# A change to a kernel

A Trainium2 kernel in raw Bass. Each change is traced through the code before it is run; then its result is given, and at the end why.

## The inputs

From the reference program:

~~~python
kernel_name = 'mk_hybrid_d2_jaxref_r8_5c1448'
~~~

The reference program's inputs, by name, type and shape:

~~~text
L0_attn_a_hidden_states: float32 [8, 256, 256]
L0_attn_a_q_a_w: float32 [192, 256]
L0_attn_a_q_a_ln_w: float32 [192]
L0_attn_a_q_b_w: float32 [3072, 192]
L0_attn_a_kv_a_w: float32 [128, 256]
L0_attn_a_kv_a_ln_w: float32 [64]
L0_attn_a_kv_b_w: float32 [4096, 64]
L0_attn_a_o_w: float32 [256, 2048]
L0_attn_b_Wq: float32 [256, 2048]
L0_attn_b_Wk: float32 [256, 2048]
L0_attn_b_Wv: float32 [256, 2048]
L0_attn_b_Wa: float32 [256, 16]
L0_attn_b_ba: float32 [16]
L0_attn_b_Wb: float32 [256, 16]
L0_attn_b_bb: float32 [16]
L0_attn_b_Wg: float32 [256, 2048]
L0_attn_b_Wo: float32 [2048, 256]
L0_attn_b_conv_q_w: float32 [2048, 1, 4]
L0_attn_b_conv_q_b: float32 [2048]
L0_attn_b_conv_k_w: float32 [2048, 1, 4]
L0_attn_b_conv_k_b: float32 [2048]
L0_attn_b_conv_v_w: float32 [2048, 1, 4]
L0_attn_b_conv_v_b: float32 [2048]
L0_attn_b_ln_w: float32 [128]
L0_attn_b_ln_b: float32 [128]
L0_ffn_weight: float32 [256, 256]
L0_ffn_bias: float32 [256]
L1_attn_a_Wq_a: float32 [256, 192]
L1_attn_a_q_norm_w: float32 [192]
L1_attn_a_Wq_b: float32 [192, 3072]
L1_attn_a_Wk_rope: float32 [256, 64]
L1_attn_a_Wkv_a: float32 [256, 64]
L1_attn_a_kv_norm_w: float32 [64]
L1_attn_a_Wkv_b: float32 [64, 4096]
L1_attn_a_Wo: float32 [2048, 256]
L1_attn_b_Wq: float32 [256, 256]
L1_attn_b_bq: float32 [256]
L1_attn_b_Wk: float32 [256, 256]
L1_attn_b_bk: float32 [256]
L1_attn_b_Wv: float32 [256, 256]
L1_attn_b_bv: float32 [256]
L1_attn_b_Wo: float32 [256, 256]
L1_attn_b_bo: float32 [256]
L1_ffn_ln1_w: float32 [256]
L1_ffn_ln2_w: float32 [256]
L1_ffn_Wq: float32 [256, 256]
L1_ffn_Wk: float32 [256, 256]
L1_ffn_Wv: float32 [256, 256]
L1_ffn_Wo: float32 [256, 256]
L1_ffn_A: float32 [256, 16]
L1_ffn_B: float32 [16, 1024]
L1_ffn_W_in_base: float32 [1024, 256]
L1_ffn_W_up_base: float32 [1024, 256]
L1_ffn_W_down: float32 [256, 1024]
~~~

## The kernel

This version passes the check below. Parts that the changes do not touch are left out, as marked.

~~~python
import concourse.bass as bass
from concourse import mybir
from collections import namedtuple
from contextlib import ExitStack
F32 = mybir.dt.float32
BF16 = mybir.dt.bfloat16
ALU = mybir.AluOpType
ACT = mybir.ActivationFunctionType
AX = mybir.AxisListType
P = 128
NB = 8
T = 256
# ... lines 13 to 21 left out
        self.per, self.base = per, 0
# ... lines 23 to 28 left out
class Core:
    def __init__(self, ctx, nc, ins):
        def sb(name, shape, dt=F32):
            return ctx.enter_context(nc.sbuf_tensor(name, shape, dt))
# ... lines 33 to 46 left out
        self.banks = ctx.enter_context(nc.psum_tensor("bank", [P, 8, 512], F32))
        self.bank = [self.banks[:, i] for i in range(8)]
# ... lines 49 to 73 left out
        columns = 1
# ... lines 75 to 81 left out
        self.core, self.ctx, self.name, self.prefix = core, ctx, name, prefix
# ... lines 83 to 230 left out
Opening = namedtuple("Opening", [
    "overlay_end", "set_up_pool", "set_up_dve", "xnT_pe", "xnT_act", "ab_pe", "ab_raw_act",
    "ab_act", "ab_dve", "gates_sp", "alpha_sp", "project_pe", "evacuate_act", "taps_dve",
    "sigmoid_act", "silu", "decay_dve", "last_dve", "kk_pe", "nT_dve", "n_pe", "n_act"])
def mla_sublayer(core, g, tern, call, following, opening):
# ... lines 236 to 248 left out
    with ExitStack() as ctx:
        def sb(name, shape, dt=F32):
            return ctx.enter_context(nc.sbuf_tensor(f"{tag}{name}", shape, dt))
# ... lines 252 to 301 left out
        sums = sb("sums", [P, 2, 2, NT])
# ... lines 303 to 312 left out
        b_prep, b_q, b_s, b_pT, b_o, b_y = (core.bank[0], core.bank[1], core.bank[3:5],
# ... lines 314 to 360 left out
        def ternary_copy_act(act, b):
# ... lines 362 to 366 left out
            nc.scalar.copy(ternary_xnT(b)[:].rearrange("p c t -> p (c t)"), ternary_bank(b)[:, :])\
# ... lines 368 to 417 left out
        def query_weights_pe(pe, half):
            pe.wait_ge(g.queries_in, queries_in)
            for c in range(2):
                rows = (P, QL1)[c]
                for j in range(8):
                    h = half * 8 + j
                    last = nc.tensor.matmul(core.bank[1 + 2 * half + c][0:rows, j * CL:(j + 1) * CL],
# ... lines 425 to 427 left out
        def query_weights_dve(dve):
            for half in range(2):
                for c, dst in ((0, wq0), (1, wq1)):
                    rows = (P, QL1)[c]
                    dve.wait_ge(g.wq_in_psum, 4 * call + 2 * half + c + 1)
                    nc.vector.tensor_copy(
                        dst[0:rows, half * 8:half * 8 + 8, 0:CL],
                        core.bank[1 + 2 * half + c][0:rows].rearrange("p (h c) -> p h c", h=8))\
# ... lines 436 to 455 left out
        def output_weights_act(act):
            if after_attention:
                act.wait_ge(tern.weight_step, WEIGHT_STEPS)
            for n, bank in enumerate(OUT_BANKS):
                act.wait_ge(g.w_out_in_psum, 4 * call + n + 1)
                nc.scalar.copy(w_out[:, 2 * n:2 * n + 2].rearrange("p a b -> p (a b)"),
# ... lines 462 to 525 left out
        def prep_early_act(act, it):
# ... lines 527 to 529 left out
            nc.scalar.copy(core.xnT[:].rearrange("p c t -> p (c t)"), b_prep[:, :])\
                .then_inc(core.xnT_ready.sem, 1)
        def prep_lat_act(act, it, tiles):
            for t in tiles:
# ... lines 534 to 537 left out
                nc.scalar.copy(lat[:, t], b_prep[:, 0:LAT]).then_inc(g.lat_ready.sem, 1)
# ... lines 539 to 558 left out
        def prep_late_act(act, it):
            half = (it + 1) % 2
            act.wait_ge(*g.latT_in_psum(it, 1))
            act.wait_ge(*g.scores_in_psum(it, 0))
            nc.scalar.copy(latT[:, half].rearrange("p a t -> p (a t)"), b_prep[:, :])\
                .then_inc(g.latT_ready.sem, 1)
            act.wait_ge(*g.latT_in_psum(it, 2))
            nc.scalar.copy(qT1[0:QL1, half], b_qT1).then_inc(g.latT_ready.sem, 1)
# ... lines 567 to 604 left out
        def abs_act(act, n):
            act.wait_ge(*g.q_in_psum(0, n + 1))
            act.wait_ge(*g.scores_in_psum(0, 2 * n - 2))
            nc.scalar.copy(q[0:CL, n % 2].rearrange("p j t -> p (j t)"), b_q[0:CL, :])\
# ... lines 609 to 620 left out
        def max_dve(dve, n, j):
# ... lines 622 to 624 left out
            for t, cols in enumerate((slice(0, P), slice(P, 3 * P))):
                last = masked_max_dve(core, probs[:, h % AHEAD, cols], b_s[j][:, cols], cols,
                                      nmax[:, h % AHEAD, t:t + 1])
            last.then_inc(g.max_ready.sem, 1)
        def exp_act(act, n, j):
# ... lines 630 to 633 left out
            for t, cols in enumerate((slice(0, P), slice(P, 3 * P))):
                own = probs[:, h % AHEAD, cols]
# ... lines 636 to 653 left out
        def transposed_act(act, n, j):
# ... lines 655 to 658 left out
            nc.scalar.copy(probsT[:, j, lo:hi], b_pT[j][:, lo:hi]).then_inc(g.probsT_ready.sem, 1)
# ... lines 660 to 693 left out
        def project_out_pe(pe, n):
# ... lines 695 to 698 left out
            for t in range(NT):
                last = nc.tensor.matmul(b_y[:, t * D:(t + 1) * D], oT[:, n % 2, t * P:(t + 1) * P],
# ... lines 701 to 703 left out
        def residual_dve(dve, it):
            dve.wait_ge(*g.y_done(it, PAIRS))
            xb = core.x[:, it].rearrange("p t d -> p (t d)")
            nc.vector.tensor_tensor(xb, xb, b_y[:, :], ALU.add).then_inc(core.x_updated.sem, 1)
# ... lines 708 to 710 left out
        with nc.Block() as block:
# ... lines 712 to 876 left out
            def _(act):
# ... lines 878 to 887 left out
                for n in range(PAIRS_ALL + 1):
# ... lines 889 to 904 left out
                    if last_slot == 1:
                        act.wait_ge(*g.lat_in_psum(NB - 2, NT))
                        act.wait_ge(tern.y_in_psum, NB - 2)
                        opening.xnT_act(act, 0, 0)
# ... lines 909 to 979 left out
GROUPS = H // GH
CHUNKS = GROUPS * NT
UNITS = NB * CHUNKS
ALL_GROUPS = NB * GROUPS
LEVELS = 6
STEPS = LEVELS + 2
HALF = P // 2
# ... lines 987 to 990 left out
MINUS_PLUS, PLUS_PLUS, TWICE = 0, HALF, 3 * HALF
class Delta:
    def __init__(self, ctx, core):
# ... lines 994 to 996 left out
        self.ab_raw = sem("ab_raw")
        self.beta_ready = sem("d_beta_ready")
        self.running_ready = sem("d_running_ready")
        self.gates_stored = sem("d_gates_stored")
        self.alpha_in = [sem("d_alpha0_in"), sem("d_alpha1_in")]
        self.running_in = sem("d_running_in")
        self.proj_in_psum, self.proj_out = sem("proj_in_psum"), sem("proj_out")
        self.tap_done, self.sigmoid_ready = sem("tap_done"), sem("sigmoid_ready")
        self.qkv_ready = sem("qkv_ready")
        self.decay_ready, self.last_ready = sem("decay_ready"), sem("d_last_ready")
        self.kk_in_psum, self.nT_ready = sem("kk_in_psum"), sem("nT_ready")
        self.qk_in_psum, self.pT_ready = sem("d_qk_in_psum"), sem("pT_ready")
        self.n_in_psum, self.n_ready = sem("n_in_psum"), sem("n_ready")
        self.v_in_psum, self.v_ready = sem("d_v_in_psum"), sem("d_v_ready")
        self.k_in_psum, self.k_ready = sem("d_k_in_psum"), sem("d_k_ready")
        self.kq_decayed = sem("kq_decayed")
        self.step_in_psum, self.step_out = sem("d_step_in_psum"), sem("d_step_out")
        self.y_in_psum, self.y_ready = sem("dy_in_psum"), sem("dy_ready")
        self.yw_ready = sem("yw_ready")
        self.state_in_psum, self.state_ready = sem("state_in_psum"), sem("state_ready")
        self.ks_in_psum, self.rhs_ready = sem("ks_in_psum"), sem("rhs_ready")
        self.o_in_psum, self.o_stats, self.o_mv = sem("do_in_psum"), sem("o_stats"), sem("o_mv")
        self.o_var, self.o_rstd, self.o_normal = sem("o_var"), sem("o_rstd"), sem("o_normal")
        self.oT_in_psum, self.oT_affine = sem("doT_in_psum"), sem("oT_affine")
        self.og_ready, self.out_done = sem("og_ready"), sem("out_done")
def delta_weights(core, ctx):
    w = Weights(core, ctx, "d", "d_")
    HW = H * P
    w.k, w.q, w.v, w.g = (w.load(n, [P, KC, HW]) for n in ("wk", "wq", "wv", "wg"))
    w.o = w.load("wo", [P, H, D])
    w.a, w.b = w.load("wa", [P, KC, H]), w.load("wb", [P, KC, H])
    w.bias_a, w.bias_b = w.load("ba", [H, 1]), w.load("bb", [1, H])
    w.taps = w.load("taps", [P, 3, H, TAPS])
    w.tap_bias = w.load("tap_bias", [P, 3, H])
    w.ln_w, w.ln_b = w.load("o_w", [P, 1]), w.load("o_b", [P, 1])
    return w
def need(eng, sem, count):
    if count > 0:
        eng.wait_ge(sem, count)
def delta_sublayer(core, mla, tern, w):
    nc, ins = core.nc, core.ins
    with ExitStack() as ctx:
        g = Delta(ctx, core)
        w_k, w_q, w_v, w_g, w_o, w_a, w_b = w.k, w.q, w.v, w.g, w.o, w.a, w.b
        b_a, b_b, taps, tap_bias, o_w, o_b = (w.bias_a, w.bias_b, w.taps, w.tap_bias, w.ln_w,
                                              w.ln_b)
        alpha_d = nc.dram_tensor("d_alpha_rows", (NB, H, T), F32).ap()
        running_d = nc.dram_tensor("d_running_rows", (NB, H, P + 1), F32).ap()
        lay = Overlay(nc)
        alphaT = lay("d_alphaT", [H, T])
        running = lay("d_running", [H, P + 1])
        zeros = lay("d_zeros", [H, P])
        beta = lay("d_beta", [P, 2, NT, H])
        nbeta = lay("d_nbeta", [P, 2, NT, H])
        g_decay = lay("d_g_decay", [P, GH, P + 1])
        raw, sigm = lay("d_raw", [P, 2, 2, T]), lay("d_sigm", [P, 2, 2, T])
        last_w = lay("d_last_w", [P, 2, GH])
        signs = lay("d_signs", [P, 5 * HALF], BF16)
        alpha = [lay("d_alpha0", [P, GH, P])]
        decay = [lay("d_decay0", [P, GH, P + 1])]
        nT0, n0 = [lay("d_nT0", [P, GH, P])], [lay("d_n0", [P, GH, P])]
        kT, qT, vT, gT = ([lay(f"d_{n}0", [P, GH, T])] for n in ("kT", "qT", "vT", "gT"))
        b_proj, b_kk, b_y, b_o, b_qk, b_out = (core.bank[0], core.bank[1], core.bank[4],
                                               core.bank[5], core.bank[6], core.bank[7])
        b_step = core.banks[:, 2:4]
        wide = lambda ap: ap.rearrange("p h t -> p (h t)")
        def ln_at(b):
            return b - 2 if b > 0 else DELTA_AT
        def convolved(G, r):
            if G == 0:
                return (kT, qT, vT)[r // 2][0][:, 2 * (r % 2):2 * (r % 2) + 2]
            return acc[:, r % 3]
        def set_up_pool(pool):
            pool.wait_ge(*mla.v_ready(NB - 2, 1))
            nc.gpsimd.memset(zeros[:], 0.0)
            nc.gpsimd.memset(decay[0][:, :, 0:1], 0.0).then_inc(g.set_up, 1)
        def set_up_dve(dve):
            nc.vector.memset(running[:, 0:1], 1.0)
            for r in range(2):
                rows = slice(r * HALF, (r + 1) * HALF)
                for n, factor in enumerate((-1.0, 1.0, 1.0, 2.0, 2.0)):
                    nc.vector.tensor_scalar(signs[rows, n * HALF:(n + 1) * HALF],
                                            core.ident[rows, rows], factor, None, ALU.mult)
        def xnT_pe(pe, b, rounds):
            pe.wait_ge(*core.ln_out(ln_at(b), NT))
            need(pe, g.proj_out, rounds)
            transpose_tokens_pe(core, b_proj, core.xn, core.ln_out, ln_at(b))\
                .then_inc(core.xnT_in_psum.sem, 1)
        def xnT_act(act, b, rounds):
            act.wait_ge(*core.xnT_in_psum(ln_at(b), 1))
            need(act, g.proj_in_psum, rounds)
            need(act, g.ab_in_psum, b)
            nc.scalar.copy(core.xnT[:].rearrange("p c t -> p (c t)"), b_proj[:, :])\
                .then_inc(core.xnT_ready.sem, 1)
        def ab_pe(pe, b):
            bank = b_qk if b > 0 else b_proj
            if b == 0:
                w.wait(pe)
            pe.wait_ge(*core.xnT_ready(ln_at(b), 1))
            need(pe, g.v_ready, b * CHUNKS - 2)
            need(pe, g.pT_ready, b * CHUNKS - 2)
            for c in range(KC):
                nc.tensor.matmul(bank[0:H, 0:T], w_a[:, c], core.xnT[:, c], start=(c == 0),
                                 stop=(c == KC - 1))
            for t in range(NT):
                out = bank[:, T + t * H:T + (t + 1) * H]
                for c in range(KC):
                    nc.tensor.matmul(out, core.xnT[:, c, t * P:(t + 1) * P], w_b[:, c],
                                     start=(c == 0), stop=False)
                last = nc.tensor.matmul(out, core.ones_row[:, 0:P], b_b[:], start=False, stop=True)
            last.then_inc(g.ab_in_psum, 1)
        def ab_raw_act(act):
            act.wait_ge(g.ab_in_psum, 1)
            nc.scalar.copy(alphaT[:], b_proj[0:H, 0:T])
            nc.scalar.copy(beta[:, 0].rearrange("p t h -> p (t h)"), b_proj[:, T:T + NT * H])\
                .then_inc(g.ab_raw, 1)
        def ab_act(act, b):
            if b == 0:
                w.wait(act)
                act.wait_ge(g.ab_raw, 1)
            else:
                act.wait_ge(g.ab_in_psum, b + 1)
            need(act, g.gates_stored, 32 * b)
            need(act, g.running_ready, b)
            need(act, g.pT_ready, (b - 1) * CHUNKS)
            need(act, g.last_ready, (b - 1) * GROUPS)
            own = beta[:, b % 2].rearrange("p t h -> p (t h)")
            nc.scalar.activation(alphaT[:], b_qk[0:H, 0:T] if b > 0 else alphaT[:], ACT.Sigmoid,
                                 bias=b_a[:])
# ... lines 1126 to 1141 left out
        def alpha_sp(sp, u):
            b, grp, c = u // CHUNKS, (u // 2) % GROUPS, u % 2
# ... lines 1144 to 1168 left out
        def evacuate_act(act, q):
# ... lines 1170 to 1186 left out
            nc.scalar.copy(wide(raw[:, r % 2]), b_proj[:, :]).then_inc(g.proj_out, 1)
# ... lines 1188 to 1237 left out
        def last_dve(dve, u):
            G, h0, c, buf, tok = where(u)
            dve.wait_ge(g.decay_ready, u + 1)
            dve.wait_ge(g.ab_ready, u // CHUNKS + 1)
            need(dve, g.yw_ready, G - 1)
            nc.vector.tensor_tensor(last_w[:, buf], decay[u % 2][:, :, P],
                                    beta[:, (u // CHUNKS) % 2, 0, h0:h0 + GH], ALU.mult)\
# ... lines 1245 to 1254 left out
        def nT_dve(dve, u):
# ... lines 1256 to 1258 left out
            dve.wait_ge(g.beta_ready, u // CHUNKS + 1)
            if u == 1:
                dve.wait_ge(g.set_up, 2)
            need(dve, g.step_in_psum, STEPS * (u - 2) + 1)
            for j in range(GH):
                last = nc.vector.scalar_tensor_tensor(
                    out=nT0[u % 2][:, j], in0=b_kk[:, j * P:(j + 1) * P],
                    scalar=nbeta[:, (u // CHUNKS) % 2, c, h0 + j:h0 + j + 1],
# ... lines 1267 to 1274 left out
        def n_act(act, u):
            act.wait_ge(g.n_in_psum, u + 1)
            need(act, g.step_in_psum, STEPS * (u - 2) + LEVELS + 1)
            nc.scalar.copy(wide(n0[u % 2][:]), b_kk[:, :]).then_inc(g.n_ready, 1)
        def k_pe(pe, u):
            G, h0, c, buf, tok = where(u)
            need(pe, g.n_ready, min(u + 2, UNITS))
# ... lines 1282 to 1285 left out
        def k_act(act, u):
            G = u // 2
            act.wait_ge(g.k_in_psum, G + 1)
            need(act, g.state_in_psum, G)
            nc.scalar.copy(wide(k_tok[:]), b_kk[:, :]).then_inc(g.k_ready, 1)
        opening = Opening(
            lay.next, set_up_pool, set_up_dve, xnT_pe, xnT_act, ab_pe, ab_raw_act, ab_act, ab_dve,
# ... lines 1293 to 1295 left out
        def sb(name, shape, dt=F32):
            return ctx.enter_context(nc.sbuf_tensor(f"d_{name}", shape, dt))
# ... lines 1298 to 1301 left out
        nT0.append(sb("nT1", [P, GH, P]))
        n0.append(sb("n1", [P, GH, P]))
        for halves, name in ((kT, "kT1"), (qT, "qT1"), (vT, "vT1"), (gT, "gT1")):
            halves.append(sb(name, [P, GH, T]))
        pT, v_tok = (sb(n, [P, 2, GH, P]) for n in ("pT", "v_tok"))
        k_tok, kg, qg = (sb(n, [P, GH, P]) for n in ("k_tok", "kg", "qg"))
        power = sb("power", [P, 2, 3 * P])
        corner = sb("corner", [P, 2, P])
        tT = sb("tT", [P, 2, GH, P])
        y, state = sb("y", [P, GH, P]), sb("state", [P, GH, P])
        yw = rhs = sb("yw", [P, GH, P])
        o_st, o_mv = sb("o_st", [P, GH, 6]), sb("o_mv", [P, GH, 2])
        o_var, o_rs = sb("o_var", [P, GH]), sb("o_rs", [P, GH])
        o_n, oT, og = (sb(n, [P, GH, P]) for n in ("o_n", "oT", "og"))
        def v_pe(pe, u):
            G, h0, c, buf, tok = where(u)
            pe.wait_ge(g.qkv_ready, G * CONV + 6)
            need(pe, g.pT_ready, u)
            if u % CHUNKS == CHUNKS - 2 and u + 2 < UNITS:
                pe.wait_ge(g.ab_ready, u // CHUNKS + 2)
            elif u == 0:
                pe.wait_ge(g.ab_ready, 1)
            for j in range(GH):
                last = nc.tensor.transpose(b_qk[:, j * P:(j + 1) * P], vT[buf][:, j, tok],
                                           core.ident[:])
            last.then_inc(g.v_in_psum, 1)
        def v_act(act, u):
            act.wait_ge(g.v_in_psum, u + 1)
            need(act, g.y_in_psum, u - 1)
            need(act, g.rhs_ready, u // 2)
            nc.scalar.copy(wide(v_tok[:, u % 2]), b_qk[:, :]).then_inc(g.v_ready, 1)
        def qk_pe(pe, u):
            G, h0, c, buf, tok = where(u)
            pe.wait_ge(g.qkv_ready, G * CONV + 4)
            pe.wait_ge(g.v_ready, u + 1)
            for j in range(GH):
                last = nc.tensor.matmul(b_qk[:, j * P:(j + 1) * P], kT[buf][:, j, tok],
                                        qT[buf][:, j, tok], start=True, stop=True)
            last.then_inc(g.qk_in_psum, 1)
        def pT_dve(dve, u):
            G, h0, c, buf, tok = where(u)
            dve.wait_ge(g.qk_in_psum, u + 1)
            need(dve, g.o_in_psum, u - 1)
            for j in range(GH):
                last = nc.vector.scalar_tensor_tensor(
                    out=pT[:, u % 2, j], in0=b_qk[:, j * P:(j + 1) * P],
                    scalar=beta[:, (u // CHUNKS) % 2, c, h0 + j:h0 + j + 1],
                    in1=decay[u % 2][:, j, 1:P + 1], op0=ALU.mult, op1=ALU.mult)
            last.then_inc(g.pT_ready, 1)
        def kq_pool(pool, G):
            buf, tok = G % 2, slice(P, T)
            pool.wait_ge(g.running_in, 16 * (G + 1))
            pool.wait_ge(g.qkv_ready, G * CONV + 4)
            need(pool, g.ks_in_psum, G)
            need(pool, g.o_in_psum, 2 * G)
            nc.gpsimd.tensor_tensor(kg[:], kT[buf][:, :, tok], g_decay[:, :, 0:P], ALU.mult)\
                .then_inc(g.kq_decayed, 1)
            nc.gpsimd.tensor_tensor(qg[:], qT[buf][:, :, tok], g_decay[:, :, 1:P + 1], ALU.mult)\
                .then_inc(g.kq_decayed, 1)
        TILES = [(s, r) for r in range(2) for s in range(2)]
        half = lambda i: slice(i * HALF, (i + 1) * HALF)
# ... lines 1363 to 1369 stand in the diff
                            tile_position=(r * HALF, s * HALF), skip_group_check=True)
            def constant(lo, source, start):
                for s, r in TILES:
                    nc.tensor.matmul(lhsT=core.ident_bf[half(r), half(r)],
                                     rhs=signs[half(r), source:source + P], start=start, stop=False,
                                     **tile(s, r, lo, P))
            if l == 0:
                for pair in range(2):
                    constant(pair * P, MINUS_PLUS, pair == 0)
                constant(lo_a, PLUS_PLUS, False)
            elif l < LEVELS - 1:
                constant(lo_a, TWICE, True)
            for pair in range(2):
                lo_v, lo_t, lo_u = pair * P, pair * P + HALF, lo_a + pair * HALF
                def operands(s, r):
                    if l == 0:
                        j = 2 * pair + s
                        return (n0[u % 2][half(r), j, half(r)], nT0[u % 2][half(r), j, half(r)],
                                core.ident[half(r), half(r)])
                    return (power[half(r), s, lo_u:lo_u + HALF], power[half(r), s, lo_v:lo_t],
                            power[half(r), s, lo_t:lo_t + HALF])
                for s, r in TILES:
                    uT, v, t = operands(s, r)
                    if 0 < l < LEVELS - 2:
                        nc.tensor.matmul(lhsT=uT, rhs=power[half(r), s, lo_v:lo_v + P], start=False,
                                         stop=True, **tile(s, r, lo_v, P))
                    elif l == 0:
                        nc.tensor.matmul(lhsT=uT, rhs=v, start=False, stop=True,
                                         **tile(s, r, lo_v, HALF))
                    elif l == LEVELS - 2:
                        nc.tensor.matmul(lhsT=uT, rhs=t, start=False, stop=True,
                                         **tile(s, r, lo_t, HALF))
                    else:
                        last = nc.tensor.matmul(lhsT=uT, rhs=t, start=(pair == 0), stop=True,
                                                **tile(s, r, pair * P + s * HALF, HALF))
                if l == 0:
                    for s, r in TILES:
                        uT, v, t = operands(s, r)
                        nc.tensor.matmul(lhsT=uT, rhs=t, start=False, stop=True,
                                         **tile(s, r, lo_t, HALF))
                if l < LEVELS - 1:
                    for s, r in TILES:
                        uT, v, t = operands(s, r)
                        last = nc.tensor.matmul(lhsT=v, rhs=uT, start=False, stop=True,
                                                **tile(s, r, lo_u, HALF))
            last.then_inc(g.step_in_psum, 1)
        def step_act(act, u, l):
            act.wait_ge(g.step_in_psum, STEPS * u + l + 1)
            if l < LEVELS - 1:
                nc.scalar.copy(power[:], b_step[:, :, 0:3 * P]).then_inc(g.step_out, 1)
                return
            need(act, g.y_in_psum, u - 1)
            for i in range(2):
                heads = tT[half(i), u % 2, :, half(i)].rearrange("p (q s) t -> p s q t", s=2)
                last = nc.scalar.copy(
                    heads, b_step[half(i), :, 0:2 * P].rearrange("p s (q t) -> p s q t", q=2)
                    [:, :, :, half(i)])
            last.then_inc(g.step_out, 1)
        def corner_pe(pe, u):
            pe.wait_ge(g.step_out, STEPS * u + LEVELS)
            for j in range(GH):
                pair, c = j // 2, j % 2
                cols = slice(3 * P + pair * HALF, 3 * P + (pair + 1) * HALF)
                nc.tensor.matmul(b_step[half(c), 0, cols], tT[half(0), u % 2, j, half(0)],
                                 core.ident[half(0), half(0)], start=True, stop=True,
                                 tile_position=(0, c * HALF), skip_group_check=True)
                last = nc.tensor.matmul(b_step[half(c), 1, cols], n0[u % 2][half(1), j, half(0)],
                                        tT[half(1), u % 2, j, half(1)], start=True, stop=True,
                                        tile_position=(HALF, c * HALF), skip_group_check=True)
            last.then_inc(g.step_in_psum, 1)
        def corner_act(act, u):
            act.wait_ge(g.step_in_psum, STEPS * u + LEVELS + 1)
# ... lines 1442 to 1458 stand in the diff
            pe.wait_ge(g.step_out, STEPS * (e + 1))
            if c == 0:
                pe.wait_ge(g.v_ready, e + 1)
            else:
                pe.wait_ge(g.rhs_ready, e // 2 + 1)
            need(pe, g.y_ready, e)
            if e == 0:
                pe.wait_ge(g.set_up, 3)
            for j in range(GH):
                last = nc.tensor.matmul(b_y[:, j * P:(j + 1) * P], tT[:, e % 2, j],
                                        v_tok[:, 0, j] if c == 0 else rhs[:, j],
                                        start=True, stop=True)
            last.then_inc(g.y_in_psum, 1)
        def y_act(act, e):
            act.wait_ge(g.y_in_psum, e + 1)
            need(act, g.o_in_psum, e)
            need(act, g.yw_ready, (e + 1) // 2)
            nc.scalar.copy(wide(y[:]), b_y[:, :]).then_inc(g.y_ready, 1)
        def yw_dve(dve, e):
            G = e // 2
            dve.wait_ge(g.y_ready, e + 1)
            dve.wait_ge(g.last_ready, G + 1)
            need(dve, g.state_in_psum, G)
            for j in range(GH):
                last = nc.vector.tensor_scalar(yw[:, j], y[:, j], last_w[:, G % 2, j:j + 1], None,
                                               ALU.mult)
            last.then_inc(g.yw_ready, 1)
        def state_pe(pe, e):
            G = e // 2
            pe.wait_ge(g.yw_ready, G + 1)
            pe.wait_ge(g.k_ready, G + 1)
            for j in range(GH):
                last = nc.tensor.matmul(b_y[:, j * P:(j + 1) * P], k_tok[:, j], yw[:, j],
                                        start=True, stop=True)
            last.then_inc(g.state_in_psum, 1)
        def state_act(act, e):
            G = e // 2
            act.wait_ge(g.state_in_psum, G + 1)
            need(act, g.ks_in_psum, G)
            need(act, g.o_in_psum, 2 * G)
            nc.scalar.copy(wide(state[:]), b_y[:, :]).then_inc(g.state_ready, 1)
        def ks_pe(pe, e):
            G = e // 2
            pe.wait_ge(g.state_ready, G + 1)
            pe.wait_ge(g.kq_decayed, 2 * G + 2)
            for j in range(GH):
                last = nc.tensor.matmul(b_y[:, j * P:(j + 1) * P], kg[:, j], state[:, j],
                                        start=True, stop=True)
            last.then_inc(g.ks_in_psum, 1)
        def rhs_dve(dve, e):
            G = e // 2
            dve.wait_ge(g.ks_in_psum, G + 1)
            dve.wait_ge(g.v_ready, e + 2)
            need(dve, g.y_in_psum, e)
            nc.vector.tensor_tensor(wide(rhs[:]), wide(v_tok[:, 1]), b_y[:, :], ALU.subtract)\
                .then_inc(g.rhs_ready, 1)
        def o_pe(pe, e):
            G, c = e // 2, e % 2
            pe.wait_ge(g.y_ready, e + 1)
            pe.wait_ge(g.pT_ready, e + 1)
            need(pe, g.oT_affine, e)
# ... lines 1520 to 1559 left out
        def oT_act(act, e):
            act.wait_ge(g.oT_in_psum, e + 1)
            need(act, g.og_ready, e)
            nc.scalar.activation(wide(oT[:]), b_o[:, :], ACT.Identity, scale=o_w[:], bias=o_b[:])\
                .then_inc(g.oT_affine, 1)
        def og_pool(pool, e):
            G, h0, c, buf, tok = where(e)
            pool.wait_ge(g.oT_affine, e + 1)
# ... lines 1568 to 1571 left out
        def out_pe(pe, e):
            G, h0, c, buf, tok = where(e)
            first, final = e % CHUNKS < 2, e % CHUNKS >= CHUNKS - 2
            pe.wait_ge(g.og_ready, e + 1)
            if e % CHUNKS == 0:
                pe.wait_ge(*core.x_updated(e // CHUNKS, 0))
            for j in range(GH):
                last = nc.tensor.matmul(b_out[:, c * D:(c + 1) * D], og[:, j], w_o[:, h0 + j],
                                        start=(e % CHUNKS == 0 and j == 0),
                                        stop=(final and j == GH - 1), skip_group_check=True)
            last.then_inc(g.out_done, 1)
        def residual_dve(dve, b):
            dve.wait_ge(g.out_done, CHUNKS * (b + 1))
            xb = core.x[:, b].rearrange("p t d -> p (t d)")
            nc.vector.tensor_tensor(xb, xb, b_out[:, :], ALU.add).then_inc(core.x_updated.sem, 1)
        def rounds_of(u):
            q = (u // 2 + 1) * RPG + (u % 2) * 4
            return q if q < ALL_GROUPS * RPG else None
        with nc.Block() as block:
            @block.sync
            def _(sp):
                for u in range(UNITS - 1):
                    alpha_sp(sp, u + 1)
                    if u % CHUNKS == CHUNKS - 2 and u + 2 < UNITS:
                        gates_sp(sp, u // CHUNKS + 1)
            @block.tensor
            def _(pe):
                for u in range(UNITS + 1):
                    e, n, q = u - 1, u % CHUNKS, rounds_of(u)
                    live = u < UNITS
                    if live:
                        step_pe(pe, u, 0)
                    if e >= 0:
                        y_pe(pe, e)
                    if u + 1 < UNITS:
                        kk_pe(pe, u + 1)
                    if n == CHUNKS - 2 and u + 2 < UNITS:
                        ab_pe(pe, u // CHUNKS + 1)
                    if live:
                        step_pe(pe, u, 1)
                    if q is not None:
                        project_pe(pe, q)
                    if live:
                        step_pe(pe, u, 2)
                    if e >= 0:
                        o_pe(pe, e)
                        if e % 2 == 0:
                            state_pe(pe, e)
                    if live:
                        step_pe(pe, u, 3)
                    if q is not None:
                        project_pe(pe, q + 1)
                    if u + 1 < UNITS:
                        n_pe(pe, u + 1)
                    if live:
                        v_pe(pe, u)
                        step_pe(pe, u, 4)
                    if q is not None:
                        project_pe(pe, q + 2)
                    if live and u % 2 == 0:
                        k_pe(pe, u)
                    if e >= 0 and e % 2 == 0:
                        ks_pe(pe, e)
                    if live:
                        step_pe(pe, u, 5)
                    if e >= 0:
                        oT_pe(pe, e)
                    if live:
                        qk_pe(pe, u)
# ... lines 1641 to 1652 stand in the diff
                for u in range(UNITS + 1):
                    e, n, G = u - 1, u % CHUNKS, u // 2
                    ahead = G + 1 if G + 1 < ALL_GROUPS and u < UNITS else None
                    if u + 1 < UNITS:
                        decay_dve(dve, u + 1)
                        if u % 2 == 1:
                            last_dve(dve, u + 1)
                    if u % 2 == 1 and ahead is not None:
                        taps_dve(dve, ahead, 3)
                    if e >= 0 and e % 2 == 0:
                        yw_dve(dve, e)
                    if n == 1 and u > 1:
                        residual_dve(dve, u // CHUNKS - 1)
                    if u + 1 < UNITS:
                        nT_dve(dve, u + 1)
                    if u % 2 == 0 and ahead is not None:
                        taps_dve(dve, ahead, 0)
                    if n == CHUNKS - 2 and u + 2 < UNITS:
                        ab_dve(dve, u // CHUNKS + 1)
                    if e >= 0:
                        o_stats_dve(dve, e)
                    if e >= 0 and u % 2 == 0:
                        o_normal_dve(dve, e)
                    if ahead is not None:
                        taps_dve(dve, ahead, 1 if u % 2 == 0 else 4)
                    if e >= 0 and u % 2 == 1:
                        o_normal_dve(dve, e)
                    if u % 2 == 0 and ahead is not None:
                        silu(dve, ahead, 0)
                    if e >= 0 and e % 2 == 0:
                        rhs_dve(dve, e)
                    if ahead is not None:
                        taps_dve(dve, ahead, 2 if u % 2 == 0 else 5)
                    if u < UNITS:
                        pT_dve(dve, u)
                    if u % 2 == 0 and ahead is not None:
                        silu(dve, ahead, 1)
                    if n == 3 and u + 5 < UNITS:
                        ln_stats_dve(core, dve, ln_at(u // CHUNKS + 1), u // CHUNKS + 1)
                    if n == 4 and u + 4 < UNITS:
                        ln_normalize_dve(core, dve, ln_at(u // CHUNKS + 1), u // CHUNKS + 1)
                residual_dve(dve, NB - 1)
            @block.scalar
            def _(act):
                for u in range(UNITS + 1):
                    e, n, G, q = u - 1, u % CHUNKS, u // 2, rounds_of(u)
                    live, odd = u < UNITS, u % 2
                    ahead = G + 1 if G + 1 < ALL_GROUPS and live else None
                    if live:
                        step_act(act, u, 0)
                    if e >= 0:
                        y_act(act, e)
                    if odd and ahead is not None:
                        sigmoid_act(act, ahead, 2)
                    if not odd and u < UNITS:
                        sigmoid_act(act, G, 5)
                    if n == CHUNKS - 2 and u + 2 < UNITS:
                        ab_act(act, u // CHUNKS + 1)
                    if live:
                        step_act(act, u, 1)
                    if q is not None:
                        evacuate_act(act, q)
                    if live:
                        step_act(act, u, 2)
                    if e >= 0 and e % 2 == 0:
                        state_act(act, e)
                    if live:
                        step_act(act, u, 3)
                    if q is not None:
                        evacuate_act(act, q + 1)
                    if u + 1 < UNITS:
                        n_act(act, u + 1)
                    if live:
                        v_act(act, u)
                        step_act(act, u, 4)
                    if ahead is not None:
                        sigmoid_act(act, ahead, 3 if odd else 0)
# ... lines 1730 to 1738 stand in the diff
                        sigmoid_act(act, ahead, 4 if odd else 1)
                    if live:
# ... lines 1741 to 1750 stand in the diff
                pool.wait_ge(g.set_up, 2)
                nc.gpsimd.memset(tT[half(1), :, :, half(0)], 0.0).then_inc(g.set_up, 1)
                pool.wait_ge(g.set_up, 3)
                for u in range(UNITS + 1):
                    e, n, G = u - 1, u % CHUNKS, u // 2
                    ahead = G + 1 if G + 1 < ALL_GROUPS and u < UNITS else None
                    if u % 2 == 0 and u < UNITS:
                        silu(pool, G, 5)
                    if u % 2 == 1 and ahead is not None:
                        silu(pool, ahead, 2)
                    if e >= 0:
                        o_rstd_pool(pool, e)
                    if u % 2 == 0 and u < UNITS:
                        kq_pool(pool, G)
                    if u % 2 == 1 and ahead is not None:
                        silu(pool, ahead, 3)
                    if e >= 0:
                        og_pool(pool, e)
                    if u % 2 == 1 and ahead is not None:
                        silu(pool, ahead, 4)
                    if n == 3 and u + 5 < UNITS:
                        ln_rstd_pool(core, pool, ln_at(u // CHUNKS + 1))
        core.ln_ran(NB - 1)
HD = D // H
GS = 4
SETS = H // GS
ROUNDS = 2
FF = 1024
FC = FF // P
HIDDEN_STEPS = FC
VW = 32
FFN, ROTARY = "F", "R"
ORDER = ([(FFN, b) for b in range(5)] +
         [item for b in range(3) for item in ((ROTARY, b), (FFN, 5 + b))] +
         [item for b in range(4) for item in ((ROTARY, 3 + b), (FFN, b))] +
         [(ROTARY, 7)] + [(FFN, b) for b in range(4, NB)])
ITEMS = len(ORDER)
SLOTS = ITEMS * SETS
RANK = [sum(kind == ORDER[j][0] for kind, _ in ORDER[:j]) for j in range(ITEMS)]
F_ITEMS = [j for j in range(ITEMS) if ORDER[j][0] == FFN]
LATE = SLOTS - 12
RATE = 1.3
STEPS_DEEP = 4
TOKENS_DEEP = 8
MOD_DEEP = 6
OT_DEEP = 4
def closing_jobs():
    jobs, waiting, credit, s = {}, [], 0.0, 0
    while s <= SLOTS or waiting:
        if s % SETS == 0 and 0 < s <= SLOTS:
            j = s // SETS - 1
            kind = ORDER[j][0]
            waiting += [(kind, j, n) for n in range(HIDDEN_STEPS if kind == FFN else 1)]
        credit = min(credit + (RATE if s < LATE else 2.0), 2.99) if waiting else 1.0
        here = []
        while waiting and credit >= 1.0 and len(here) < 2 and (not here or waiting[0][1] == here[0][1]):
            here.append(waiting.pop(0))
            credit -= 1.0
        if here:
            jobs[s] = here
# ... lines 1811 to 1858 left out
def small_stream(core, wf, wr, out):
    nc = core.nc
    with ExitStack() as ctx:
        def sb(name, shape, dt=F32):
            return ctx.enter_context(nc.sbuf_tensor(f"s_{name}", shape, dt))
# ... lines 1864 to 1881 left out
        heads, b_side, b_step, b_y = (core.banks[:, 0:GS], core.bank[7],
# ... lines 1883 to 1978 left out
        def xnT_act(act, j):
            act.wait_ge(*core.xnT_in_psum(j - 1, 1))
            old = j - TOKENS_DEEP
            if is_ffn(old):
                need(act, g.gate_up_in_psum, HIDDEN_STEPS * (RANK[old] + 1))
            need(act, g.qk_in_psum, ROUNDS * (old + 1))
            nc.scalar.copy(xT[:, j % TOKENS_DEEP].rearrange("p c t -> p (c t)"), b_side[:, :])\
                .then_inc(core.xnT_ready.sem, 1)
# ... lines 1987 to 1995 left out
        def v_evacuate(eng, j):
# ... lines 1997 to 1999 left out
            if is_ffn(j):
                last = nc.scalar.copy(v[:, j % 2, :, :, 0:HD], values)
# ... lines 2002 to 2021 left out
        def qk_act(act, j, r_):
            need(act, g.qk_in_psum, ROUNDS * j + r_ + 1)
            own_rows_act(act, j, r_, b_side[:, 0:T])
            nc.scalar.copy(qk[:, j % 2, r_, 1], b_side[:, T:2 * T]).then_inc(g.qk_ready, 1)
# ... lines 2026 to 2095 left out
        def side_act(act, j, k):
# ... lines 2097 to 2100 left out
            elif -1 <= j < ITEMS - 1:
                if k == 1:
                    xnT_act(act, j + 1)
# ... lines 2104 to 2116 left out
        def scores_pe(pe, s):
# ... lines 2118 to 2121 left out
            for cols, tok, keys in ((slice(0, P), slice(0, P), P),
                                    (slice(P, 3 * P), slice(P, T), T)):
                for i in range(GS):
                    rows = slice(32 * i, 32 * (i + 1))
                    last = nc.tensor.matmul(heads[:, i, cols], qm[rows, j % 2, k // 2, k % 2, tok],
                                            qk[rows, j % 2, k // 2, 1, 0:keys],
                                            start=(cols.start == 0), stop=True, tile_position=(32 * i, 0),
                                            skip_group_check=True)
            last.then_inc(g.scores_in_psum, 1)
        def max_dve(dve, s, members_):
            need(dve, g.scores_in_psum, s + 1)
            need(dve, g.probsT_in_psum, GS * (s - 1))
            for i in members_:
                for t, cols in ((0, slice(0, P)), (1, slice(P, 3 * P))):
                    masked_max_dve(core, probs[:, s % 2, i, cols], heads[:, i, cols], cols,
                                   nmax[:, s % 2, t, i:i + 1]).then_inc(g.max_ready, 1)
        def exp_act(act, s):
            for i in range(GS):
                for t, cols in ((0, slice(0, P)), (1, slice(P, 3 * P))):
                    need(act, g.max_ready, 2 * (GS * s + i) + t + 1)
                    own = probs[:, s % 2, i, cols]
# ... lines 2143 to 2145 left out
        def transposes_pe(pe, s):
            for i in range(GS):
                need(pe, g.probs_ready, GS * s + i + 1)
                for n in range(3):
                    last = nc.tensor.transpose(heads[:, i, n * P:(n + 1) * P],
                                               probs[:, s % 2, i, n * P:(n + 1) * P], core.ident[:])
                last.then_inc(g.probsT_in_psum, 1)
        def copy_act(act, s):
            need(act, g.pv_in_psum, s)
            for i in (0, 2):
                need(act, g.probsT_in_psum, GS * s + i + 1)
                nc.scalar.copy(probsT[:, i], heads[:, i, 0:SCORE_COLS]).then_inc(g.copied_act, 1)
        def copy_dve(dve, s):
            need(dve, g.pv_in_psum, s)
            for i in (1, 3):
                need(dve, g.probsT_in_psum, GS * s + i + 1)
                nc.vector.tensor_copy(probsT[:, i], heads[:, i, 0:SCORE_COLS])\
# ... lines 2163 to 2183 left out
        def oT_dve(dve, s):
            j, k = s // SETS, s % SETS
            cols = slice(HD * (k % 2), HD * (k % 2 + 1))
# ... lines 2187 to 2191 left out
            nc.vector.tensor_tensor(blocks(scaled[:])[:, :, cols], blocks(turned[:])[:, :, 0:HD],
# ... lines 2193 to 2201 left out
        def out_pe(pe, j):
            need(pe, g.oT_ready, 2 * (j + 1))
            need(pe, g.residual_done, j)
            for c in range(KC):
                for t in range(NT):
                    last = nc.tensor.matmul(b_y[:, t * D:(t + 1) * D],
# ... lines 2208 to 2230 left out
        def gate_up_pe(pe, j, step):
            f = HIDDEN_STEPS * RANK[j] + step
            need(pe, g.act_ready, f - 1)
            for n, w in enumerate((wf.w_up, wf.w_in)):
                for c in range(KC):
                    nc.tensor.matmul(b_step[f % 2][:, n * T:(n + 1) * T],
# ... lines 2237 to 2239 left out
        def modulate_pe(pe, j, step):
            f = HIDDEN_STEPS * RANK[j] + step
            need(pe, g.modh_ready, RANK[j] + 1)
            nc.tensor.matmul(b_step[f % 2][:, T:2 * T], wf.b[:, step * P:(step + 1) * P],
                             modh[:, RANK[j] % MOD_DEEP], start=False, stop=True,
                             skip_group_check=True).then_inc(g.gate_up_in_psum, 1)
        def gate_act(act, j, step):
# ... lines 2247 to 2249 left out
            nc.scalar.activation(gate_t[:, f % 2], b_step[f % 2][:, T:2 * T], ACT.Tanh, scale=0.5)\
                .then_inc(g.gate_tanh, 1)
        def hidden_dve(dve, j, step):
# ... lines 2253 to 2255 left out
            nc.vector.scalar_tensor_tensor(out=silu[:, f % 2], in0=gate_t[:, f % 2], scalar=1.0,
                                           in1=b_step[f % 2][:, T:2 * T], op0=ALU.add,
# ... lines 2258 to 2262 left out
            nc.vector.tensor_tensor(hidden[:, f % STEPS_DEEP], silu[:, f % 2], b_step[f % 2][:, 0:T],
                                    ALU.mult).then_inc(g.act_ready, 1)
        def down_pe(pe, j, step):
# ... lines 2266 to 2269 left out
            for t in range(NT):
                last = nc.tensor.matmul(b_y[:, t * D:(t + 1) * D],
# ... lines 2272 to 2275 left out
        def residual_dve(dve, j):
# ... lines 2277 to 2279 left out
            nc.vector.scalar_tensor_tensor(out=xb, in0=b_y[:, :], scalar=0.5 if is_ffn(j) else 1.0,
# ... lines 2281 to 2409 left out
        core = Core(ctx, nc, ins)
# ... lines 2411 to 2516 left out
~~~

## The check

Each version is built for the chip and then run in the instruction-level simulator with its race detector on. The run must end, and the outputs must be finite and agree with the reference within bounds. A version can fail by a data race, a semaphore race, a deadlock, NaN or inf, wrong values, a read of memory that it has not written, or a refusal by the build. The simulator fills memory that was never written with NaN and refuses most reads of bytes that still belong to an earlier tile.

## Change 1, to the kernel above

~~~diff
--- before.py
+++ after.py
@@ -1363,7 +1363,7 @@
         def step_pe(pe, u, l):
             if l == 0:
                 pe.wait_ge(g.n_ready, u + 1)
-            need(pe, g.step_out, STEPS * u + l)
+            need(pe, g.step_out, STEPS * u + l if l > 0 else STEPS * u - 1)
             lo_a = 2 * P
             def tile(s, r, lo, width):
                 return dict(out=b_step[half(s), r, lo:lo + width],
@@ -1442,17 +1442,20 @@
             nc.scalar.copy(corner[:], b_step[:, :, 3 * P:4 * P]).then_inc(g.step_out, 1)
         def join_pe(pe, u):
             pe.wait_ge(g.step_out, STEPS * u + LEVELS + 1)
+            need(pe, g.y_ready, u)
+            need(pe, g.rhs_ready, (u + 1) // 2 if u % 2 == 1 else 0)
             for j in range(GH):
                 pair, c = j // 2, j % 2
                 cols = half(pair)
-                last = nc.tensor.matmul(b_step[half(0), c, cols], corner[half(c), 0, cols],
+                out = b_y[half(0), c * P + pair * HALF:c * P + (pair + 1) * HALF]
+                last = nc.tensor.matmul(out, corner[half(c), 0, cols],
                                         corner[half(c), 1, cols], start=True, stop=True,
                                         tile_position=(c * HALF, 0), skip_group_check=True)
             last.then_inc(g.step_in_psum, 1)
         def join_act(act, u):
             act.wait_ge(g.step_in_psum, STEPS * (u + 1))
             heads = tT[half(0), u % 2, :, half(1)].rearrange("p (q s) t -> p s q t", s=2)
-            nc.scalar.copy(heads, b_step[half(0), :, 0:P].rearrange("p s (q t) -> p s q t", q=2))\
+            nc.scalar.copy(heads, b_y[half(0), 0:2 * P].rearrange("p (s q t) -> p s q t", s=2, q=2))\
                 .then_inc(g.step_out, 1)
         def y_pe(pe, e):
             c = e % 2
@@ -1641,12 +1644,12 @@
                         corner_pe(pe, u)
                     if q is not None:
                         project_pe(pe, q + 3)
-                    if live:
-                        join_pe(pe, u)
                     if e >= 0:
                         out_pe(pe, e)
                     if n == CHUNKS - 3 and u + 3 < UNITS:
                         xnT_pe(pe, u // CHUNKS + 1, q + 4)
+                    if live:
+                        join_pe(pe, u)
             @block.vector
             def _(dve):
                 taps_dve(dve, 0, CONV - 1)
@@ -1730,9 +1733,9 @@
                     if q is not None:
                         evacuate_act(act, q + 2)
                     if live:
+                        step_act(act, u, 5)
                         if not odd:
                             k_act(act, u)
-                        step_act(act, u, 5)
                     if e >= 0:
                         oT_act(act, e)
                     if ahead is not None:
@@ -1741,10 +1744,10 @@
                         corner_act(act, u)
                     if q is not None:
                         evacuate_act(act, q + 3)
+                    if n == CHUNKS - 3 and u + 3 < UNITS:
+                        xnT_act(act, u // CHUNKS + 1, q + 4)
                     if live:
                         join_act(act, u)
-                    if n == CHUNKS - 3 and u + 3 < UNITS:
-                        xnT_act(act, u // CHUNKS + 1, q + 4)
             @block.gpsimd
             def _(pool):
                 nc.gpsimd.memset(decay[1][:, :, 0:1], 0.0).then_inc(g.set_up, 1)
~~~

### Trace

1. Hunks.
- `step_pe`: the `step_out` wait for l = 0 falls from 8u to 8u-1.
- `join_pe`: adds waits on `y_ready` and `rhs_ready`. Output moves from `b_step` (banks 2 and 3) to `b_y` (bank 4), partitions 0-63, columns `c*P + pair*HALF`.
- `join_act`: reads bank 4, columns 0:256.
- PE loop: `join_pe` goes after `out_pe` and `xnT_pe`.
- ACT loop: `step_act(u, 5)` goes before `k_act`; `xnT_act` goes before `join_act`.

2. Does the weaker l = 0 wait free banks 2 and 3 too soon? Per unit, `step_out` gets six increments from `step_act`, the seventh from `corner_act` and the eighth from `join_act`, all from ACT in order. For u = 1 the wait is 7, so `corner_act(0)` has finished its read of `3*P:4*P`, and the `step_act` reads came before it. `join_act(0)` no longer reads these banks. For u = 0 the value is -1 and `need` skips it. For u = 63, if UNITS is 64, it is 503 = 8*62+7. The weaker wait covers every remaining reader.

3. `power`, `corner` and `tT`. `step_act(u, 0)` waits for 8u+1 on `step_in_psum`, past every PE read of `power` in unit u-1. `corner_act(u)` waits for 8u+7, past `join_pe(u-1)`. `join_act(u)` writes `tT[.., u % 2, ..]` after `need(act, g.y_in_psum, u - 1)` in `step_act(u, 5)`, so `y_pe(u-2)` has read that half. `y_pe(u)` still waits for `STEPS * (e + 1)`, which includes `join_act(u)`.

4. Can `join_pe` overwrite live `b_y` data?
- u = 0: no earlier user of `b_y` in this block; bank 4 was last used in the preceding block.
- u = 1: `y_ready >= 1` covers `y_act(0)`. State, ks and rhs of G = 0 follow, and `rhs_ready >= 1` closes the last reader, `rhs_dve(0)`.
- u = 2: e = 1 has only y, and `y_ready >= 2` closes it.
- u = 63: 63 and 32 match `y_act(62)` and `rhs_dve(62)`, G = 31.

   The next writer is `y_pe(u)`, behind `join_act(u)` through `step_out`. Cross-engine order on bank 4 holds.

5. Layout. PE puts head j = 2*pair+c at column c*128+pair*64. ACT splits 256 columns as `(s q t)` with s = 2, q = 2, t = 64, and `tT` takes `(q s)`. With s = c and q = pair, the heads agree. Each product is one `start=True` matmul, so clearing the bank's bits loses no partial sum.

6. Does a new wait close a cycle? At u = 1, `rhs_dve(0)` needs `ks_pe(0)` and `v_act(1)`, both issued before `join_pe(1)` and `join_act(1)`. `xnT_pe` still precedes `xnT_act`'s wait, and neither needs the current join. `out_pe(u-1)` needs `og_pool(u-1)`, with no printed wait on join(u). `k_pe` precedes `step_pe(u, 5)`, whose operands do not involve `k_act`, so swapping `k_act` and `step_act` is harmless. The bodies of `taps_dve` and `o_rstd_pool` are left out; no cycle shows in the printed lines.

7. PE against PE inside `join_pe`. The four matmuls carry `tile_position=(c * HALF, 0)` with c = 0, 1, 0, 1: row tiles 0, 64, 0, 64. The old output was `b_step[half(0), c, cols]`, so row tile 0 wrote bank 2 and row tile 64 wrote bank 3. The new outputs all lie in bank 4, partitions 0-63:
- j = 0: row tile 0, columns 0:64.
- j = 1: row tile 64, columns 128:192.
- j = 2: row tile 0, columns 64:128.
- j = 3: row tile 64, columns 192:256.

   Does anything order j = 0 before j = 1? No wait stands between them; only the final one increments. The Trainium skill's PSUM page says different row tiles may not access one bank at the same time, that software must order them, and that two such writes of one tiling mode into one bank × quadrant raise PSUM_COLLISION; disjoint columns do not help. Its TensorE page says tiles of different row groups run concurrently, with starts about 4 ns apart, so queue order does not separate them. The rest of the printed code keeps row tiles in separate banks: `step_pe` uses `b_step[half(s), r, ...]`, `corner_pe` uses bank index 0 for row 0 and 1 for row HALF, `scores_pe` gives each i its own bank. The conflict stays open and occurs first at u = 0.

8. Weighing. Semaphore counts, bank reuse across engines, layout and queue orders close. The one fault is the unordered pair of row tiles writing bank 4, present in every unit. Values would otherwise be right. Whether the simulator's detector models this same-engine conflict is the remaining doubt; the forecast is a PSUM bank conflict reported at the first join.

Verdict before the run: it fails with a data race (chance of passing: 39 in 100).

### Result

The version failed with a data race.

~~~text
PsumBankConflict: PSUM bank conflict (core 0): PE WRITE(bank) and the earlier PE WRITE(bank) both use PSUM bank 4, partitions 0-31, and nothing orders them: the earlier instruction is PE instruction #1854 and engine PE is only synchronized with PE instructions through #1849. PSUM collision: two Tensor Engine matmuls from different row tiles (stationary operands at SBUF partitions 0 and 64, tiling mode 64x64) write the same PSUM bank quadrant (partitions 0-63 and 0-63) without ordering. The PE array runs different row tiles of one tiling mode concurrently; on trn2 this is NRT error 1004 (PSUM_COLLISION) at 4 or more fp32 columns per matmul and silently wrong sums at 1-2 columns.
Prior Instruction I-7573 :  PE Matmult wait:S[d_step_out]>=7 out=[dt.float32@bank_set+2048:[[4096, 64], [1, 64]]] in=[dt.float32@d_corner_set+128:[[256, 64], [1, 64]], dt.float32@d_corner_set:[[256, 64], [1, 64]]] start_tensor_calc=True stop_tensor_calc=True tile_size=(64, 64) tile_position=(0, 0) 
Current Instruction I-7574 :  PE Matmult out=[dt.float32@bank_set+2176:[[4096, 64], [1, 64]]] in=[dt.float32@d_corner_set+16512:[[256, 64], [1, 64]], dt.float32@d_corner_set+16384:[[256, 64], [1, 64]]] start_tensor_calc=True stop_tensor_calc=True tile_size=(64, 64) tile_position=(64, 0) 
~~~

## Trying a fix

Step 7 of the trace already found this fault. I-7573 (row tile 0, `bank_set+2048`) is j = 0, and I-7574 (row tile 64, `+2176`) is j = 1 in bank 4. The repair here orders the row tiles by a completion wait, while the output stays off `b_step`.

~~~diff
--- before.py
+++ after.py
@@ -1012,4 +1012,5 @@
         self.kq_decayed = sem("kq_decayed")
         self.step_in_psum, self.step_out = sem("d_step_in_psum"), sem("d_step_out")
+        self.join_in_psum = sem("d_join_in_psum")
         self.y_in_psum, self.y_ready = sem("dy_in_psum"), sem("dy_ready")
         self.yw_ready = sem("yw_ready")
@@ -1445,12 +1446,14 @@
             need(pe, g.y_ready, u)
             need(pe, g.rhs_ready, (u + 1) // 2 if u % 2 == 1 else 0)
-            for j in range(GH):
-                pair, c = j // 2, j % 2
-                cols = half(pair)
-                out = b_y[half(0), c * P + pair * HALF:c * P + (pair + 1) * HALF]
-                last = nc.tensor.matmul(out, corner[half(c), 0, cols],
-                                        corner[half(c), 1, cols], start=True, stop=True,
-                                        tile_position=(c * HALF, 0), skip_group_check=True)
-            last.then_inc(g.step_in_psum, 1)
+            for c in range(2):
+                if c == 1:
+                    pe.wait_ge(g.join_in_psum, u + 1)
+                for pair in range(2):
+                    cols = half(pair)
+                    out = b_y[half(0), c * P + pair * HALF:c * P + (pair + 1) * HALF]
+                    last = nc.tensor.matmul(out, corner[half(c), 0, cols],
+                                            corner[half(c), 1, cols], start=True, stop=True,
+                                            tile_position=(c * HALF, 0), skip_group_check=True)
+                last.then_inc(g.join_in_psum if c == 0 else g.step_in_psum, 1)
         def join_act(act, u):
             act.wait_ge(g.step_in_psum, STEPS * (u + 1))
~~~

Both row tile 0 products finish before row tile 64 writes bank 4. `join_in_psum` rises once per unit and reaches u + 1 at the wait; `step_in_psum` keeps eight increments per unit. The wait needs only matmuls already issued, so it adds no cycle. Remaining risks are one more semaphore in a total that is not fully printed, and a fault in the moved waits that the early stop hid. Neither shows in the printed lines, so a pass is likely. Chance of passing: 86 in 100.

The patched version passed the check.

The pass confirms that a completion wait between the row tiles closes the reported conflict; the patched version was not run on a chip. The patch cures the fault: `join_in_psum` puts both row tile 0 products before the row tile 64 pair, and the output stays in bank 4. It gives up the overlap of the two row tiles inside the join. The printed lines show no second place to mend.

## Why change 1 failed

The rule is in the message and on the Trainium skill's PSUM page: different row tiles of one tiling mode must not write one bank × quadrant unordered, even at disjoint columns. Before the change `b_step[half(0), c, cols]` gave each row tile its own bank. A chip would be harmed too: each matmul has 64 fp32 columns, and at 4 or more the PSUM page gives error 1004. Not run on a chip.

The trace in hindsight. The forecast was right, and step 7 decided it and holds. Its claim that the conflict occurs first at u = 0 fits the printed wait of 7, which is 8*0+7. Step 4 on the preceding block's use of bank 4, and step 6 on `taps_dve` and `o_rstd_pool`, rested on left-out lines. The result settles the doubt in step 8: the checker does track row tiles of the same engine. The patched version keeps the weaker l = 0 wait and passes, which agrees with step 2 in the simulator.

To carry over. When matmuls with different row positions in `tile_position` are moved to another PSUM bank, list row tile, bank and partitions for each one. Two row tiles of one tiling mode must not write one bank × quadrant unordered, whatever their columns: give them separate banks, or put a wait or an explicit drain between them.
